# A change to a kernel

A Trainium2 kernel in Tile. Each change is traced through the code before it is run; then its result is given, and at the end why.

## The inputs

The reference program's inputs, by name, type and shape:

~~~text
L0_attn_x: float32 [32, 512, 256]
L0_attn_dn_g: float32 [256]
L0_attn_dn_b: float32 [256]
L0_attn_gates_w: float32 [256, 768]
L0_attn_gates_b: float32 [768]
L0_attn_lr_w: float32 [256, 1]
L0_attn_lr_b: float32 [1]
L0_attn_out_w: float32 [256, 256]
L0_attn_out_b: float32 [256]
L0_attn_mn_g: float32 [256]
L0_attn_mn_b: float32 [256]
L0_attn_w1: float32 [256, 256]
L0_attn_b1: float32 [256]
L0_attn_w2: float32 [256, 256]
L0_attn_b2: float32 [256]
L0_ffn_w_gate: int32 [768, 256]
L0_ffn_w_up: int32 [768, 256]
L0_ffn_w_down: int32 [256, 768]
~~~

## The kernel

This version passes the check below. Lines that stand in the diff are not repeated here, as marked.

~~~python
from contextlib import ExitStack
import concourse.bass as bass
import concourse.tile as tile
from concourse import mybir
from concourse.bass import ts
from concourse.masks import make_identity
from concourse._compat import with_exitstack
F32 = mybir.dt.float32
I32 = mybir.dt.int32
AF = mybir.ActivationFunctionType
ALU = mybir.AluOpType
AX = mybir.AxisListType
P = 128
B = 32
EPS = 1e-5
WSCALE = 1.0 / 127.0
@with_exitstack
def kernel_body(
    ctx: ExitStack,
    tc: tile.TileContext,
    x: bass.AP,
    dn_g: bass.AP,
    dn_b: bass.AP,
    gates_w: bass.AP,
    gates_b: bass.AP,
    lr_w: bass.AP,
    lr_b: bass.AP,
    out_w: bass.AP,
    out_b: bass.AP,
    mn_g: bass.AP,
    mn_b: bass.AP,
    w1: bass.AP,
    b1: bass.AP,
    w2: bass.AP,
    b2: bass.AP,
    w_gate: bass.AP,
    w_up: bass.AP,
    w_down: bass.AP,
    out: bass.AP,
):
    nc = tc.nc
    N, T, C = x.shape
    HID = w_gate.shape[0]
    NT = T // P
    NF = C // P
    NH = HID // P
    NB = P // B
    NS = 2
# ... lines 49 to 58 stand in the diff
    low = const.tile([P, len(LEVELS), P], F32)
    nc.gpsimd.memset(low, 0.0)
    for l, s in enumerate(LEVELS):
        nb = P // (2 * s)
        first = low[:, l, :].rearrange("p (a h r) -> p a h r", a=nb, h=2)[:, :, 0, :]
        nc.gpsimd.memset(first, 1.0)
        nc.gpsimd.affine_select(
            out=first, in_=first, pattern=[[-2 * s, nb], [0, s]],
            compare_op=ALU.is_ge, fill=0.0, base=-s, channel_multiplier=1,
        )
        nc.gpsimd.affine_select(
            out=first, in_=first, pattern=[[2 * s, nb], [0, s]],
            compare_op=ALU.is_ge, fill=0.0, base=2 * s - 1, channel_multiplier=-1,
        )
    own = const.tile([P, CQ, B], F32)
    nc.gpsimd.memset(own, 0.0)
    for q in range(NQ):
        mine = own[q * (P // NQ) : (q + 1) * (P // NQ), :, :]
        nc.gpsimd.affine_select(
            out=mine, in_=mine, pattern=[[-1, CQ], [1, B]],
            compare_op=ALU.not_equal, fill=1.0, base=-q * CQ, channel_multiplier=0,
        )
    NY = 2
    ybase = []
    for i in range(NY):
        t = const.tile([P, NT, P], F32, name=f"ybase{i}")
        nc.gpsimd.memset(t, 0.0)
        ybase.append(t)
    xpool = ctx.enter_context(tc.tile_pool(name="xpool", bufs=4))
    wk = ctx.enter_context(tc.tile_pool(name="wk", bufs=2))
    small = ctx.enter_context(tc.tile_pool(name="small", bufs=4))
    dram = ctx.enter_context(tc.tile_pool(name="dram", bufs=2, space=bass.MemoryType.DRAM))
# ... lines 91 to 108 stand in the diff
        nc.sync.dma_start(t, src.rearrange("(c p) o -> p c o", p=P))
# ... lines 110 to 183 stand in the diff
                        pp[:, m, :], lhsT=leftT[:, o, ts(m, P)], rhs=right[:, o, :],
# ... lines 185 to 213 stand in the diff
    def dequant(src, dst, name):
        rows, cols = src.shape
        nr, ncl = rows // P, cols // P
        k = 1024 // cols
        for r0 in range(0, nr, k):
            m = min(k, nr - r0)
            wi = wk.tile([P, m, cols], I32, tag="h", name=f"{name}_i{r0}")
            nc.sync.dma_start(
                wi, src[r0 * P : (r0 + m) * P].rearrange("(r p) c -> p r c", p=P)
            )
            wf = wk.tile([P, m, cols], F32, tag="hT", name=f"{name}_f{r0}")
            nc.vector.tensor_scalar(wf, wi, WSCALE, None, ALU.mult)
            for cc in range(ncl):
                pt = ps_t.tile([P, 512], F32, tag="tp", name=f"{name}_t{cc}_{r0}")
                for r in range(m):
                    nc.tensor.transpose(pt[:, ts(r, P)], wf[:, r, ts(cc, P)], ident)
                nc.scalar.copy(dst[:, cc, r0 * P : (r0 + m) * P], pt[:, : m * P])
    def stats(src, tag):
        st = small.tile([P, NT, nc.vector.BN_STATS_DIM], F32, tag="bnst", name=f"bnst_{tag}")
        mv = small.tile([P, NT, nc.vector.BN_AGGR_DIM], F32, tag="bnmv", name=f"bnmv_{tag}")
# ... lines 234 to 244 stand in the diff
        rsqrt(r, ve)
        h = wk.tile([P, NT, C], F32, tag="h", name=f"h_{tag}")
        for c in range(NT):
            nc.vector.tensor_scalar(
                h[:, c, :], src[:, c, :], mv[:, c, 0:1], r[:, c : c + 1],
# ... lines 250 to 255 stand in the diff
            for c in range(NT):
                nc.tensor.transpose(pt[:, ts(c, P)], src[:, c, ts(f, P)], ident)
            if gain is None:
                nc.scalar.copy(dst[:, f, :], pt)
            else:
                nc.scalar.activation(
# ... lines 262 to 288 stand in the diff
            nc.scalar.activation(
# ... lines 290 to 311 stand in the diff
            nc.vector.tensor_tensor_reduce(
# ... lines 313 to 359 stand in the diff
        diag = flat[:, 0 : B * B : B + 1]
        di = small.tile([P, B], F32, tag="di", name=f"di_{g}", bufs=2)
        nc.vector.reciprocal(di, diag)
        ndi = small.tile([P, B], F32, tag="ndi", name=f"ndi_{g}", bufs=2)
        nc.vector.tensor_scalar(ndi, di, -1.0, None, ALU.mult)
        nc.vector.tensor_tensor(
            blocks, blocks, ndi.unsqueeze(2).to_broadcast([P, B, B]), ALU.mult
        )
# ... lines 368 to 373 stand in the diff
                t[:, :, : i + 1], xc[:, :, : i + 1],
# ... lines 375 to 398 stand in the diff
                nc.tensor.matmul(
                    pw[:, b, :], lhsT=s.gd[:, b, :], rhs=xi[:, b, :], start=True, stop=True
                )
            wi = wk.tile([P, NT, P], F32, tag="wi", name=f"wi_{n}_{sz}")
            nc.vector.tensor_tensor(wi, pw, spread(low[:, l, :]), ALU.mult)
            yield
            py = ps_a.tile([P, NT, P], F32, tag="mm", name=f"py_{n}_{sz}")
            for b in range(NT):
                nc.tensor.matmul(
                    py[:, b, :], lhsT=wi[:, b, :], rhs=yi[:, b, :], start=True, stop=True
                )
            yn = wk.tile([P, NT, P], F32, tag="yi", name=f"yi_{n}_{sz}", bufs=3)
            nc.vector.tensor_tensor(yn, yi, py, ALU.subtract)
            yi = yn
            yield
            if l < len(LEVELS) - 1:
                pt = ps_t.tile([P, NT, P], F32, tag="tp", name=f"pxi_{n}_{sz}")
                for b in range(NT):
                    nc.tensor.transpose(pt[:, b, :], yi[:, b, :], ident)
                xi = wk.tile([P, NT, P], F32, tag="xi", name=f"xi_{n}_{2 * sz}")
# ... lines 419 to 425 stand in the diff
                nc.vector.tensor_scalar(rhs, s.a[:, 0, :], s.kn[:, 0:1], None, ALU.mult)
            else:
                pr = ps_a.tile([P, C], F32, tag="mm", name=f"pr_{n}_{i}")
                for j in range(i):
                    nc.tensor.matmul(
                        pr, lhsT=s.go[j][:, ts(i - j - 1, P)], rhs=p_[:, j, :],
                        start=(j == 0), stop=(j == i - 1),
                    )
                nc.vector.scalar_tensor_tensor(
# ... lines 435 to 546 stand in the diff
def kernel(**inputs):
    import numpy as _np
    import concourse.bacc as _bacc
    import concourse.tile as _tile
    from concourse import mybir as _mybir
    from concourse.bass_utils import run_bass_kernel_spmd as _run
    nc = _bacc.Bacc("TRN2", target_bir_lowering=False, num_devices=1)
    arrays, args = {}, []
    for name in _INS:
        a = _np.ascontiguousarray(inputs[name])
        arrays[f"in_{name}_dram"] = a
        args.append(nc.dram_tensor(f"in_{name}_dram", a.shape, _mybir.dt.from_np(a.dtype), kind="ExternalInput").ap())
    for i, (shape, dtype) in enumerate(_OUTS):
        dt = _mybir.dt.from_np(_np.dtype(dtype))
        args.append(nc.dram_tensor(f"out_{i}_dram", shape, dt, kind="ExternalOutput").ap())
    with _tile.TileContext(nc) as tc:
        kernel_body(tc, *args)
    r = _run(nc, [arrays], core_ids=[0])
    got = tuple(r.results[0][f"out_{i}_dram"] for i in range(len(_OUTS)))
    return got[0]
~~~

## The check

Each version is built for the chip and then run in the instruction-level simulator with its race detector on. The run must end, and the outputs must be finite and agree with the reference within bounds. A version can fail by a data race, a semaphore race, a deadlock, NaN or inf, wrong values, a read of memory that it has not written, or a refusal by the build. The simulator fills memory that was never written with NaN and refuses most reads of bytes that still belong to an earlier tile. Tile gives a tile its slot at its first write; tiles of one tag take their slots in the order in which the code first writes them, while other ready work may be reordered; a deadlock over slots is found when the kernel is built.

## Change 1, to the kernel above

~~~diff
--- before.py
+++ after.py
@@ -49,10 +49,11 @@
     NQ = P // (NS * NB * NT)
     CQ = B // NQ
     LEVELS = [32, 64]
+    N_SOLVE = 4
     const = ctx.enter_context(tc.tile_pool(name="const", bufs=1))
     ident = const.tile([P, P], F32)
     make_identity(nc, ident)
-    half = const.tile([P, NT], F32)
+    half = const.tile([P, NS * NT], F32)
     nc.gpsimd.memset(half, 0.5)
     neghalf = const.tile([P, 2 * NT], F32)
     nc.gpsimd.memset(neghalf, -0.5)
@@ -91,18 +92,34 @@
     ps_t = ctx.enter_context(tc.tile_pool(name="ps_t", bufs=2, space=bass.MemoryType.PSUM))
     ps_a = ctx.enter_context(tc.tile_pool(name="ps_a", bufs=3, space=bass.MemoryType.PSUM))
     ps_f = ctx.enter_context(tc.tile_pool(name="ps_f", bufs=3, space=bass.MemoryType.PSUM))
-    def load_x(n):
-        xt = xpool.tile([P, NT, C], F32, tag="x", name=f"x_{n}")
+    def load_x(n, why="first"):
+        xt = xpool.tile([P, NT, C], F32, tag="x", name=f"x_{why}_{n}")
         nc.sync.dma_start(xt, x[n].rearrange("(c p) d -> p c d", p=P))
         return xt
-    x_tiles = {n: load_x(n) for n in range(min(NS, N))}
+    def queue(i):
+        return (nc.sync, nc.scalar)[i % 2]
+    sides = []
+    class Side:
+        def __init__(self, gen, steps, cols):
+            self.gen, self.rate, self.owed = gen, steps / cols, 0.0
+            self.over = False
+            sides.append(self)
+        def run(self, cols):
+            self.owed += cols * self.rate
+            while self.owed >= 1.0 and not self.over:
+                self.owed -= 1.0
+                self.over = next(self.gen, self) is self
+        def finish(self):
+            for _ in self.gen:
+                pass
+            self.over = True
+            sides.remove(self)
+    def spend(cols):
+        for side in sides:
+            side.run(cols)
     def by_feature(src, name):
         t = const.tile([P, src.shape[0] // P], F32, tag=name, name=name)
-        nc.sync.dma_start(t, src.rearrange("(c p) -> p c", p=P))
-        return t
-    def over_partitions(src, name, pool=const):
-        t = pool.tile([P, src.shape[0]], F32, tag=name, name=name)
-        nc.sync.dma_start(t, src.partition_broadcast(P))
+        nc.scalar.dma_start(t, src.rearrange("(c p) -> p c", p=P))
         return t
     def matrix(src, name):
         t = const.tile([P, src.shape[0] // P, src.shape[1]], F32, tag=name, name=name)
@@ -110,74 +127,86 @@
         return t
     GC = 3 * C + 1
     LAST = P - 1
+    CUTS = [(C, 2 * C), (0, C), (2 * C, GC)]
     wa = const.tile([P, NF, C], F32, name="wa")
     lT = const.tile([P, NF, C], F32, name="lT")
     rv = const.tile([P, NF, C], F32, name="rv")
     wl = const.tile([P, C], F32, name="wl")
     obrow = const.tile([P, C], F32, name="obrow")
-    def fold_gates():
-        dng = by_feature(dn_g, "dng")
-        dnb = by_feature(dn_b, "dnb")
-        gw = []
-        for f in range(NF):
-            t = wk.tile([P, GC], F32, tag="a", name=f"gw{f}", bufs=4)
-            nc.sync.dma_start(t[:, 0 : 3 * C], gates_w[f * P : (f + 1) * P, :])
-            nc.sync.dma_start(t[:, 3 * C : GC], lr_w[f * P : (f + 1) * P, :])
-            gw.append(t)
-        gb = wk.tile([1, GC], F32, tag="h0", name="gb", bufs=4)
-        nc.sync.dma_start(gb[:, 0 : 3 * C], gates_b.unsqueeze(0))
-        nc.sync.dma_start(gb[:, 3 * C : GC], lr_b.unsqueeze(0))
-        wlast = wk.tile([P, GC], F32, tag="h0", name="wlast", bufs=4)
-        nc.sync.dma_start(wlast[:, 0 : 3 * C], gates_w[C - 1].partition_broadcast(P))
-        nc.sync.dma_start(wlast[:, 3 * C : GC], lr_w[C - 1].partition_broadcast(P))
-        glast = const.tile([P, 1], F32, name="glast")
-        nc.sync.dma_start(glast, dn_g[C - 1 : C].partition_broadcast(P))
-        ow = wk.tile([P, NF, C], F32, tag="hid", name="ow", bufs=NH + 1)
-        nc.sync.dma_start(ow, out_w.rearrange("(c p) o -> p c o", p=P))
-        obs = wk.tile([P, C], F32, tag="rhs", name="obs", bufs=3)
-        nc.sync.dma_start(obs, out_b.partition_broadcast(P))
-        nc.vector.tensor_scalar(obrow, obs, ident[:, LAST:P], None, ALU.mult)
-        put = wk.tile([P, NF, P], F32, tag="rhs", name="put", bufs=3)
-        nc.gpsimd.memset(put, 0.0)
-        nc.vector.tensor_copy(put[:, :, LAST:P], dnb.unsqueeze(2))
-        cuts = [(0, 512), (512, GC)]
-        biases = []
-        for lo_, hi_ in cuts:
-            pb = ps_a.tile([P, 512], F32, tag="mm", name=f"pbias_{lo_}")
+    sel = const.tile([1, P], F32, name="sel")
+    nc.gpsimd.memset(sel, 0.0)
+    nc.gpsimd.memset(sel[:, LAST:P], 1.0)
+    class Gates:
+        def __init__(self):
+            self.gw = [
+                wk.tile([P, GC], F32, tag="a", name=f"gw{f}", bufs=4) for f in range(NF)
+            ]
+            self.gb = wk.tile([1, GC], F32, tag="h0", name="gb", bufs=4)
+            self.wlast = wk.tile([P, GC], F32, tag="h0", name="wlast", bufs=4)
+            self.wt = [wk.tile([P, GC], F32, tag="dp", name=f"wt{f}") for f in range(NF)]
+            self.load(*CUTS[0])
+            self.dng = by_feature(dn_g, "dng")
+            self.dnb = by_feature(dn_b, "dnb")
+            self.glast = const.tile([P, 1], F32, name="glast")
+            nc.scalar.dma_start(self.glast, dn_g[C - 1 : C].partition_broadcast(P))
+            self.put = wk.tile([P, NF, P], F32, tag="rhs", name="put", bufs=3)
+            nc.gpsimd.memset(self.put, 0.0)
+            nc.vector.tensor_copy(self.put[:, :, LAST:P], self.dnb.unsqueeze(2))
+        def load(self, lo_, hi_):
+            top = min(hi_, 3 * C)
+            for f in range(NF):
+                nc.scalar.dma_start(
+                    self.gw[f][:, lo_:top], gates_w[f * P : (f + 1) * P, lo_:top]
+                )
+            nc.scalar.dma_start(self.gb[:, lo_:top], gates_b[lo_:top].unsqueeze(0))
+            nc.scalar.dma_start(
+                self.wlast[:, lo_:top], gates_w[C - 1, lo_:top].partition_broadcast(P)
+            )
+            if hi_ > top:
+                for f in range(NF):
+                    nc.scalar.dma_start(self.gw[f][:, top:hi_], lr_w[f * P : (f + 1) * P, :])
+                nc.scalar.dma_start(self.gb[:, top:hi_], lr_b.unsqueeze(0))
+                nc.scalar.dma_start(
+                    self.wlast[:, top:hi_], lr_w[C - 1].partition_broadcast(P)
+                )
+        def fold(self, lo_, hi_):
+            cut = slice(lo_, hi_)
+            pb = ps_f.tile([P, 512], F32, tag="mm", name=f"pbias_{lo_}")
+            pb = pb[:, : hi_ - lo_]
             for f in range(NF):
                 nc.tensor.matmul(
-                    pb[:, : hi_ - lo_], lhsT=put[:, f, :], rhs=gw[f][:, lo_:hi_],
+                    pb, lhsT=self.put[:, f, :], rhs=self.gw[f][:, cut],
                     start=(f == 0), stop=False,
                 )
-            nc.tensor.matmul(
-                pb[:, : hi_ - lo_], lhsT=sel, rhs=gb[:, lo_:hi_], start=False, stop=True
-            )
-            biases.append(pb)
-        nc.vector.tensor_scalar(wlast, wlast, glast, None, ALU.mult)
-        wt = []
-        for f in range(NF):
-            nc.vector.tensor_scalar(gw[f], gw[f], dng[:, f : f + 1], None, ALU.mult)
-            t = wk.tile([P, GC], F32, tag="aT", name=f"wt{f}", bufs=4)
-            nc.vector.tensor_tensor(t, gw[f], wlast, ALU.subtract)
-            wt.append(t)
-        for (lo_, hi_), pb in zip(cuts, biases):
+            nc.tensor.matmul(pb, lhsT=sel, rhs=self.gb[:, cut], start=False, stop=True)
+            nc.vector.tensor_scalar(
+                self.wlast[:, cut], self.wlast[:, cut], self.glast, None, ALU.mult
+            )
+            for f in range(NF):
+                nc.vector.scalar_tensor_tensor(
+                    out=self.wt[f][:, cut], in0=self.gw[f][:, cut],
+                    scalar=self.dng[:, f : f + 1], in1=self.wlast[:, cut],
+                    op0=ALU.mult, op1=ALU.subtract,
+                )
             nc.vector.tensor_tensor(
-                wt[NF - 1][:, lo_:hi_], wt[NF - 1][:, lo_:hi_], pb[:, : hi_ - lo_], ALU.add
-            )
-        for f in range(NF):
-            nc.scalar.copy(wa[:, f, :], wt[f][:, C : 2 * C])
-        def turned(lo_, name):
+                self.wt[NF - 1][:, cut], self.wt[NF - 1][:, cut], pb, ALU.add
+            )
+        def keys(self):
+            self.fold(*CUTS[0])
+            for f in range(NF):
+                nc.scalar.copy(wa[:, f, :], self.wt[f][:, C : 2 * C])
+        def turned(self, lo_, name):
             dst = wk.tile([P, NF, C], F32, tag="hid", name=name, bufs=NH + 1)
             for o in range(NF):
                 pt = ps_t.tile([P, 512], F32, tag="tp", name=f"p{name}_{o}")
                 for f in range(NF):
                     nc.tensor.transpose(
-                        pt[:, ts(f, P)], wt[f][:, lo_ + o * P : lo_ + (o + 1) * P], ident
+                        pt[:, ts(f, P)], self.wt[f][:, lo_ + o * P : lo_ + (o + 1) * P], ident
                     )
                 nc.scalar.copy(dst[:, o, :], pt[:, :C])
             return dst
-        def product(dst, leftT, right, name):
-            pp = ps_a.tile([P, NF, C], F32, tag="mm", name=f"p{name}")
+        def product(self, dst, leftT, right, name):
+            pp = ps_f.tile([P, NF, C], F32, tag="mm", name=f"p{name}")
             for m in range(NF):
                 for o in range(NF):
                     nc.tensor.matmul(
@@ -185,29 +214,34 @@
                         start=(o == 0), stop=(o == NF - 1),
                     )
             nc.scalar.copy(dst, pp)
-        kT_ = turned(C, "wkT")
-        qT_ = turned(0, "wqT")
-        product(lT, kT_, qT_, "lT")
-        vT_ = turned(2 * C, "wvT")
-        product(rv, vT_, ow, "rv")
-        ones = wk.tile([P, P], F32, tag="xt", name="ones")
-        nc.gpsimd.memset(ones, 1.0)
-        spread_ = wk.tile([P, NF, P], F32, tag="xc", name="spread")
-        pl = ps_a.tile([P, C], F32, tag="mm", name="pwl")
-        for f in range(NF):
-            nc.vector.tensor_scalar(spread_[:, f, :], ident, wt[f][:, 3 * C : GC], None, ALU.mult)
-            nc.tensor.matmul(pl[:, ts(f, P)], lhsT=ones, rhs=spread_[:, f, :], start=True, stop=True)
-        nc.scalar.copy(wl, pl)
-    sel = const.tile([1, P], F32, name="sel")
-    nc.gpsimd.memset(sel, 0.0)
-    nc.gpsimd.memset(sel[:, LAST:P], 1.0)
-    fold_gates()
-    w1s = matrix(w1, "w1s")
-    b1s = by_feature(b1, "b1s")
-    mng = by_feature(mn_g, "mng")
-    mnb = by_feature(mn_b, "mnb")
-    w2s = matrix(w2, "w2s")
-    b2s = over_partitions(b2, "b2s")
+        def rest(self):
+            self.fold(*CUTS[1])
+            self.fold(*CUTS[2])
+            kT_ = self.turned(C, "wkT")
+            qT_ = self.turned(0, "wqT")
+            vT_ = self.turned(2 * C, "wvT")
+            self.product(lT, kT_, qT_, "lT")
+            self.product(rv, vT_, self.ow, "rv")
+            ones = wk.tile([P, P], F32, tag="xt", name="ones")
+            nc.gpsimd.memset(ones, 1.0)
+            spread_ = wk.tile([P, NF, P], F32, tag="xc", name="spread")
+            pl = ps_f.tile([P, C], F32, tag="mm", name="pwl")
+            for f in range(NF):
+                nc.vector.tensor_scalar(
+                    spread_[:, f, :], ident, self.wt[f][:, 3 * C : GC], None, ALU.mult
+                )
+                nc.tensor.matmul(
+                    pl[:, ts(f, P)], lhsT=ones, rhs=spread_[:, f, :], start=True, stop=True
+                )
+            nc.scalar.copy(wl, pl)
+        def load_rest(self):
+            self.load(*CUTS[1])
+            self.load(*CUTS[2])
+            self.ow = wk.tile([P, NF, C], F32, tag="hid", name="ow", bufs=NH + 1)
+            nc.scalar.dma_start(self.ow, out_w.rearrange("(c p) o -> p c o", p=P))
+            obs = wk.tile([P, C], F32, tag="rhs", name="obs", bufs=3)
+            nc.scalar.dma_start(obs, out_b.partition_broadcast(P))
+            nc.vector.tensor_scalar(obrow, obs, ident[:, LAST:P], None, ALU.mult)
     wgT = const.tile([P, NF, HID], F32, name="wgT")
     wuT = const.tile([P, NF, HID], F32, name="wuT")
     wdT = const.tile([P, NH, C], F32, name="wdT")
@@ -234,11 +268,12 @@
         for c in range(NT):
             nc.vector.bn_stats(st[:, c, :], src[:, c, :])
             nc.vector.bn_aggr(mv[:, c, :], st[:, c, :])
+            yield
         return mv
     def rsqrt(dst, src):
         nc.gpsimd.tensor_tensor(dst, src, neghalf[:, : src.shape[1]], ALU.pow)
     def layernorm(src, tag):
-        mv = stats(src, tag)
+        mv = yield from stats(src, tag)
         ve = small.tile([P, NT], F32, tag="ve", name=f"ve_{tag}")
         nc.vector.tensor_scalar(ve, mv[:, :, 1], EPS, None, ALU.add)
         r = small.tile([P, NT], F32, tag="r", name=f"r_{tag}")
@@ -250,6 +285,12 @@
                 ALU.subtract, ALU.mult,
             )
         return h
+    def all_of(gen):
+        while True:
+            try:
+                next(gen)
+            except StopIteration as e:
+                return e.value
     def to_features(src, dst, tag, gain=None, shift=None):
         for f in range(NF):
             pt = ps_t.tile([P, 512], F32, tag="tp", name=f"tp_{tag}_{f}")
@@ -262,27 +303,28 @@
                     dst[:, f, :], pt, AF.Identity,
                     bias=shift[:, f : f + 1], scale=gain[:, f : f + 1],
                 )
+        spend(T)
         return dst
     def spread(m):
         return m.unsqueeze(1).to_broadcast([P, NT, P])
     class Seq:
-        pass
-    def gram(n, given, slot):
-        s = Seq()
-        s.n, s.x = n, x_tiles.pop(n)
-        mv = stats(s.x, f"a{n}")
+        def __init__(self, n):
+            self.n = n
+            self.gd = None
+    def normalized(s):
+        n = s.n
+        mv = yield from stats(s.x, f"a{n}")
         vv = small.tile([P, 2 * NT], F32, tag="vv", name=f"vv_{n}")
         nc.vector.tensor_scalar(vv[:, :NT], mv[:, :, 1], EPS, None, ALU.add)
-        rc = small.tile([P, NT], F32, tag="rc", name=f"rc_{n}")
-        nc.vector.reciprocal(rc, vv[:, :NT])
-        nc.vector.tensor_tensor(vv[:, NT:], mv[:, :, 1], rc, ALU.mult)
-        nc.vector.tensor_scalar(vv[:, NT:], vv[:, NT:], EPS, None, ALU.add)
+        nc.vector.scalar_tensor_tensor(
+            out=vv[:, NT:], in0=vv[:, :NT], scalar=EPS, in1=mv[:, :, 1],
+            op0=ALU.mult, op1=ALU.add,
+        )
         rr = small.tile([P, 2 * NT], F32, tag="rr", name=f"rr_{n}")
         rsqrt(rr, vv)
-        r12 = small.tile([P, NT], F32, tag="r12", name=f"r12_{n}")
-        nc.vector.tensor_tensor(r12, rr[:, :NT], rr[:, NT:], ALU.mult)
         nm = small.tile([P, NT], F32, tag="nm", name=f"nm_{n}")
         nc.vector.tensor_scalar(nm, mv[:, :, 0], -1.0, None, ALU.mult)
+        yield
         s.h0 = wk.tile([P, NT, C], F32, tag="h0", name=f"h0_{n}", bufs=4)
         left = small.tile([P, NT], F32, tag="left", name=f"left_{n}")
         for c in range(NT):
@@ -290,22 +332,23 @@
                 s.h0[:, c, :], s.x[:, c, :], AF.Identity, bias=nm[:, c : c + 1], scale=1.0,
                 accum_out=left[:, c : c + 1],
             )
+            yield
         nc.vector.tensor_scalar(left, left, 1.0 / C, None, ALU.mult)
         s.a = wk.tile([P, NT, C], F32, tag="a", name=f"a_{n}", bufs=4)
         nc.gpsimd.memset(s.a[:, :, C - 1 : C], 1.0)
         for c in range(NT):
             nc.vector.tensor_scalar(
-                s.a[:, c, : C - 1], s.h0[:, c, : C - 1], left[:, c : c + 1], r12[:, c : c + 1],
-                ALU.subtract, ALU.mult,
-            )
+                s.a[:, c, : C - 1], s.h0[:, c, : C - 1], left[:, c : c + 1],
+                rr[:, NT + c : NT + c + 1], ALU.subtract, ALU.mult,
+            )
+            yield
         for c in range(NT):
-            nc.gpsimd.tensor_scalar(
-                s.h0[:, c, :], s.h0[:, c, :], left[:, c : c + 1], rr[:, c : c + 1],
-                ALU.subtract, ALU.mult,
-            )
-        nc.gpsimd.tensor_tensor(s.x, s.x, b2s.unsqueeze(1).to_broadcast([P, NT, C]), ALU.add)
-        s.aT = wk.tile([P, NF, T], F32, tag="aT", name=f"aT_{n}", bufs=4)
-        to_features(s.a, s.aT, f"a{n}")
+            nc.scalar.activation(
+                s.h0[:, c, :], s.h0[:, c, :], AF.Copy, scale=rr[:, c : c + 1]
+            )
+            yield
+    def rates(s):
+        n = s.n
         s.lr = small.tile([P, NT], F32, tag="lr", name=f"lr_{n}", bufs=5)
         for c in range(NT):
             junk = wk.tile([P, C], F32, tag="junk", name=f"jl_{n}_{c}", bufs=1)
@@ -313,47 +356,65 @@
                 out=junk, in0=s.a[:, c, :], in1=wl, scale=1.0, scalar=0.0,
                 op0=ALU.mult, op1=ALU.add, accum_out=s.lr[:, c : c + 1],
             )
-        kT = wk.tile([P, NF, T], F32, tag="kT", name=f"kT_{n}", bufs=1)
-        for o in range(NF):
-            pk = ps_a.tile([P, 512], F32, tag="mm", name=f"pk_{n}_{o}")
-            for f in range(NF):
-                nc.tensor.matmul(
-                    pk, lhsT=wa[:, f, ts(o, P)], rhs=s.aT[:, f, :],
-                    start=(f == 0), stop=(f == NF - 1),
-                )
-            nc.scalar.copy(kT[:, o, :], pk)
-        s.gd = wk.tile([P, NT, P], F32, tag="gd", name=f"gd_{n}", bufs=3)
-        s.go = {}
-        ss = small.tile([P, NT], F32, tag="ss", name=f"ss_{n}")
-        for j in range(NT):
-            w = (NT - j) * P
-            pg = ps_a.tile([P, 512], F32, tag="mm", name=f"pg_{n}_{j}")
-            for f in range(NF):
-                nc.tensor.matmul(
-                    pg[:, :w], lhsT=kT[:, f, ts(j, P)], rhs=kT[:, f, j * P :],
-                    start=(f == 0), stop=(f == NF - 1),
-                )
-            nc.scalar.copy(s.gd[:, j, :], pg[:, 0:P])
-            if j < NT - 1:
-                s.go[j] = wk.tile([P, w - P], F32, tag=f"go{j}", name=f"go_{n}_{j}", bufs=3)
-                nc.vector.tensor_copy(s.go[j], pg[:, P:w])
+            yield
+    def to_keys(s):
+        s.aT = wk.tile([P, NF, T], F32, tag="aT", name=f"aT_{s.n}", bufs=3)
+        to_features(s.a, s.aT, f"a{s.n}")
+    def keys(s, o):
+        n = s.n
+        if o == 0:
+            s.kT = wk.tile([P, NF, T], F32, tag="kT", name=f"kT_{n}", bufs=2)
+        pk = ps_a.tile([P, 512], F32, tag="mm", name=f"pk_{n}_{o}")
+        for f in range(NF):
+            nc.tensor.matmul(
+                pk, lhsT=wa[:, f, ts(o, P)], rhs=s.aT[:, f, :],
+                start=(f == 0), stop=(f == NF - 1),
+            )
+        nc.scalar.copy(s.kT[:, o, :], pk)
+        spend(NF * 512)
+    def gram(s, j):
+        n = s.n
+        if j == 0:
+            s.gd = wk.tile([P, NT, P], F32, tag="gd", name=f"gd_{n}", bufs=2)
+            s.go = {}
+        w = (NT - j) * P
+        pg = ps_a.tile([P, 512], F32, tag="mm", name=f"pg_{n}_{j}")
+        for f in range(NF):
+            nc.tensor.matmul(
+                pg[:, :w], lhsT=s.kT[:, f, ts(j, P)], rhs=s.kT[:, f, j * P :],
+                start=(f == 0), stop=(f == NF - 1),
+            )
+        nc.scalar.copy(s.gd[:, j, :], pg[:, 0:P])
+        if j < NT - 1:
+            s.go[j] = wk.tile([P, w - P], F32, tag=f"go{j}", name=f"go_{n}_{j}", bufs=2)
+            nc.vector.tensor_copy(s.go[j], pg[:, P:w])
+        spend(NF * w)
+    def give(s, given, slot):
         for i in range(NB):
             rows = slice(i * B, (i + 1) * B)
-            nc.sync.dma_start(given[slot, i].rearrange("b r c -> r b c"), s.gd[rows, :, rows])
-        for j in range(NT):
-            junk = wk.tile([P, C], F32, tag="junk", name=f"js_{n}_{j}", bufs=1)
-            nc.vector.tensor_tensor_reduce(
-                out=junk[:, :P], in0=s.gd[:, j, :], in1=ident, scale=1.0, scalar=0.0,
-                op0=ALU.mult, op1=ALU.add, accum_out=ss[:, j : j + 1],
-            )
-        s.kn = small.tile([P, NT], F32, tag="kn", name=f"kn_{n}", bufs=5)
-        nc.gpsimd.tensor_tensor(s.kn, ss, half, ALU.pow)
-        return s
+            queue(i).dma_start(given[slot, i].rearrange("b r c -> r b c"), s.gd[rows, :, rows])
+    def norms(g, seqs):
+        ss = small.tile([P, NS, NT], F32, tag="ss", name=f"ss_{g}", bufs=2)
+        for slot, s in enumerate(seqs):
+            for j in range(NT):
+                junk = wk.tile([P, C], F32, tag="junk", name=f"js_{s.n}_{j}", bufs=1)
+                nc.vector.tensor_tensor_reduce(
+                    out=junk[:, :P], in0=s.gd[:, j, :], in1=ident, scale=1.0, scalar=0.0,
+                    op0=ALU.mult, op1=ALU.add, accum_out=ss[:, slot, j : j + 1],
+                )
+                yield
+        kn = small.tile([P, NS, NT], F32, tag="kn", name=f"kn_{g}", bufs=2)
+        nc.gpsimd.tensor_tensor(
+            kn.rearrange("p s t -> p (s t)"), ss.rearrange("p s t -> p (s t)"), half, ALU.pow
+        )
+        for slot, s in enumerate(seqs):
+            s.kn = kn[:, slot, :]
+        yield
     def invert(g, given, seqs):
         blocks = wk.tile([P, B, B], F32, tag="blocks", name=f"blocks_{g}", bufs=1)
         rows = P // NQ
         for q in range(NQ):
-            nc.sync.dma_start(
+            queue(q).dma_start(
                 blocks[q * rows : (q + 1) * rows], given.rearrange("s i b r c -> (s i b) r c")
             )
         flat = blocks.rearrange("p i j -> p (i j)")
@@ -368,6 +429,7 @@
         nc.vector.memset(diag, 1.0)
         xc = wk.tile([P, CQ, B], F32, tag="xc", name=f"xc_{g}")
         nc.vector.tensor_tensor(xc, own, di.unsqueeze(1).to_broadcast([P, CQ, B]), ALU.mult)
+        yield
         for i in range(1, B):
             t = wk.tile([P, CQ, B], F32, tag="xt", name=f"xt_{g}_{i}")
             nc.vector.tensor_tensor(
@@ -375,24 +437,25 @@
                 blocks[:, i, : i + 1].unsqueeze(1).to_broadcast([P, CQ, i + 1]), ALU.mult,
             )
             nc.vector.tensor_reduce(xc[:, :, i], t[:, :, : i + 1], axis=AX.X, op=ALU.add)
-        found = dram.tile([NS * NB, B, NT, B], F32, tag="found", name=f"found_{g}")
+            yield
+        found = dram.tile([NS, NB, NT, B, B], F32, tag="found", name=f"found_{g}")
         for q in range(NQ):
-            for b in range(NT):
-                nc.sync.dma_start(
-                    found[:, q * CQ : (q + 1) * CQ, b, :],
-                    xc[q * rows + b : (q + 1) * rows : NT, :, :],
-                )
+            queue(q).dma_start(
+                found.rearrange("s i b c r -> (s i b) c r")[:, q * CQ : (q + 1) * CQ, :],
+                xc[q * rows : (q + 1) * rows],
+            )
         for slot, s in enumerate(seqs):
             s.y = ybase[s.n % NY]
             for i in range(NB):
                 mine = slice(i * B, (i + 1) * B)
-                nc.sync.dma_start(s.y[mine, :, mine], found[slot * NB + i])
+                queue(i).dma_start(
+                    s.y[mine, :, mine], found[slot, i].rearrange("b c r -> c b r")
+                )
     def solve(s):
         n = s.n
         yi = s.y
         xi = wk.tile([P, NT, P], F32, tag="xi", name=f"xi_{n}_32")
         nc.vector.transpose(xi.rearrange("p b r -> p (b r)"), yi.rearrange("p b r -> p (b r)"))
-        yield
         for l, sz in enumerate(LEVELS):
             pw = ps_a.tile([P, NT, P], F32, tag="mm", name=f"pw_{n}_{sz}")
             for b in range(NT):
@@ -419,7 +482,7 @@
                 nc.scalar.copy(xi, pt)
                 yield
         p_ = wk.tile([P, NT - 1, C], F32, tag="p", name=f"p_{n}")
-        dp = wk.tile([P, NT, C], F32, tag="dp", name=f"dp_{n}")
+        s.dp = wk.tile([P, NT, C], F32, tag="dp", name=f"dp_{n}")
         for i in range(NT):
             rhs = wk.tile([P, C], F32, tag="rhs", name=f"rhs_{n}_{i}", bufs=3)
             if i == 0:
@@ -435,112 +498,254 @@
                     out=rhs, in0=s.a[:, i, :], scalar=s.kn[:, i : i + 1], in1=pr,
                     op0=ALU.mult, op1=ALU.subtract,
                 )
+                yield
             pu = ps_a.tile([P, C], F32, tag="mm", name=f"pu_{n}_{i}")
             nc.tensor.matmul(pu, lhsT=yi[:, i, :], rhs=rhs, start=True, stop=True)
             if i < NT - 1:
                 nc.scalar.copy(p_[:, i, :], pu)
-            nc.vector.tensor_scalar(dp[:, i, :], pu, s.lr[:, i : i + 1], None, ALU.mult)
-            yield
-        def contract(lhs, rhs, nk, name):
-            pp = ps_a.tile([P, NF, C], F32, tag="mm", name=f"p{name}_{n}")
+            nc.vector.tensor_scalar(s.dp[:, i, :], pu, s.lr[:, i : i + 1], None, ALU.mult)
+            yield
+    def contract(s, lhs, rhs, nk, name):
+        pp = ps_a.tile([P, NF, C], F32, tag="mm", name=f"p{name}_{s.n}")
+        for o in range(NF):
+            for c in range(nk):
+                nc.tensor.matmul(
+                    pp[:, o, :], lhsT=lhs[:, c, ts(o, P)], rhs=rhs[:, c, :],
+                    start=(c == 0), stop=(c == nk - 1),
+                )
+        spend(NF * nk * C)
+        return pp
+    def gather(s):
+        s.fT = wk.tile([P, NF, C], F32, tag="fz", name=f"fT_{s.n}", bufs=4)
+        nc.scalar.copy(s.fT, contract(s, s.dp, s.a, NT, "f"))
+    def through_values(s):
+        s.z = wk.tile([P, NF, C], F32, tag="fz", name=f"z_{s.n}", bufs=4)
+        nc.scalar.copy(s.z, contract(s, s.fT, rv, NF, "z"))
+    def through_keys(s):
+        pm = contract(s, lT, s.z, NF, "m")
+        s.m = wk.tile([P, NF, C], F32, tag="fz", name=f"m_{s.n}", bufs=4)
+        nc.scalar.copy(s.m[:, : NF - 1, :], pm[:, : NF - 1, :])
+        nc.vector.tensor_tensor(s.m[:, NF - 1, :], pm[:, NF - 1, :], obrow, ALU.add)
+    class Project:
+        def __init__(self, ps, acc, srcT, w, nk, tag):
+            self.ps, self.acc, self.srcT, self.w, self.nk, self.tag = ps, acc, srcT, w, nk, tag
+        def step(self, c):
+            if c % 2 == 0:
+                self.po = self.ps.tile([P, 2, C], F32, tag="mm", name=f"po_{self.tag}_{c}")
+            for f in range(self.nk):
+                src = self.srcT[f] if isinstance(self.srcT, list) else self.srcT[:, f, :]
+                nc.tensor.matmul(
+                    self.po[:, c % 2, :], lhsT=src[:, ts(c, P)], rhs=self.w[:, f, :],
+                    start=(f == 0), stop=(f == self.nk - 1),
+                )
+            if c % 2 == 1:
+                both = self.acc[:, c - 1 : c + 1, :]
+                nc.vector.tensor_tensor(both, both, self.po, ALU.add)
+            spend(self.nk * C)
+    def answer(s):
+        return Project(ps_a, s.h0, s.aT, s.m, NF, f"d{s.n}")
+    def before_mlp(s):
+        n = s.n
+        s.h = all_of(layernorm(s.h0, f"m{n}"))
+        s.acc = s.xb
+        nc.vector.tensor_tensor(s.acc, s.acc, s.h0, ALU.add)
+    def reload(s):
+        s.xb = load_x(s.n, "again")
+        nc.vector.tensor_tensor(
+            s.xb, s.xb, b2s.unsqueeze(1).to_broadcast([P, NT, C]), ALU.add
+        )
+    def mlp_turn(s):
+        s.hT = wk.tile([P, NF, T], F32, tag="hT", name=f"hT_m{s.n}")
+        to_features(s.h, s.hT, f"m{s.n}", mng, mnb)
+    def mlp_in(s, o):
+        n = s.n
+        if o == 0:
+            s.act = wk.tile([P, NF, T], F32, tag="act", name=f"act_{n}", bufs=2)
+        pa = ps_f.tile([P, 512], F32, tag="mm", name=f"pa_{n}_{o}")
+        for f in range(NF):
+            nc.tensor.matmul(
+                pa, lhsT=w1s[:, f, ts(o, P)], rhs=s.hT[:, f, :],
+                start=(f == 0), stop=(f == NF - 1),
+            )
+        nc.scalar.activation(s.act[:, o, :], pa, AF.Relu, bias=b1s[:, o : o + 1], scale=1.0)
+        spend(NF * 512)
+    def mlp_out(s, half_):
+        if half_ == 0:
+            s.project = Project(ps_f, s.acc, s.act, w2s, NF, f"m{s.n}")
+        for c in (2 * half_, 2 * half_ + 1):
+            s.project.step(c)
+        if half_ == 1:
+            s.h = all_of(layernorm(s.acc, f"f{s.n}"))
+    def gated_turn(s):
+        s.hT = wk.tile([P, NF, T], F32, tag="hT", name=f"hT_f{s.n}")
+        to_features(s.h, s.hT, f"f{s.n}")
+        s.hid = []
+    def gate(s, o):
+        pg = ps_f.tile([P, 512], F32, tag="mm", name=f"pgate_{s.n}_{o}")
+        for f in range(NF):
+            nc.tensor.matmul(
+                pg, lhsT=wgT[:, f, ts(o, P)], rhs=s.hT[:, f, :],
+                start=(f == 0), stop=(f == NF - 1),
+            )
+        g = wk.tile([P, T], F32, tag="hid", name=f"hid_{s.n}_{o}", bufs=NH + 1)
+        nc.scalar.activation(g, pg, AF.Silu)
+        s.hid.append(g)
+        spend(NF * 512)
+    def up(s, o):
+        pu = ps_f.tile([P, 512], F32, tag="mm", name=f"pup_{s.n}_{o}")
+        for f in range(NF):
+            nc.tensor.matmul(
+                pu, lhsT=wuT[:, f, ts(o, P)], rhs=s.hT[:, f, :],
+                start=(f == 0), stop=(f == NF - 1),
+            )
+        nc.vector.tensor_tensor(s.hid[o], s.hid[o], pu, ALU.mult)
+        spend(NF * 512)
+    def down(s, c):
+        if c == 0:
+            s.project = Project(ps_f, s.acc, s.hid, wdT, NH, f"f{s.n}")
+        s.project.step(c)
+        if c == NT - 1:
+            nc.sync.dma_start(out[s.n].rearrange("(c p) d -> p c d", p=P), s.acc)
+    def gated_units(s):
+        for o in range(NH):
+            yield lambda: gate(s, o)
+            yield lambda: up(s, o)
+        for c in range(NT):
+            yield lambda: down(s, c)
+    n_pairs = N // NS
+    pairs = [[Seq(g * NS + i) for i in range(NS)] for g in range(n_pairs)]
+    def prepare(seqs):
+        gens = [normalized(s) for s in seqs]
+        while gens:
+            for gen in list(gens):
+                if next(gen, gens) is gens:
+                    gens.remove(gen)
+                yield
+    def solution(seqs):
+        gens = [solve(s) for s in seqs]
+        while gens:
+            for gen in list(gens):
+                if next(gen, gens) is gens:
+                    gens.remove(gen)
+            yield
+    def gram_phase(g, new, old):
+        given = dram.tile([NS, NB, NT, B, B], F32, tag="given", name=f"given_{g}")
+        for s in new:
             for o in range(NF):
-                for c in range(nk):
-                    nc.tensor.matmul(
-                        pp[:, o, :], lhsT=lhs[:, c, ts(o, P)], rhs=rhs[:, c, :],
-                        start=(c == 0), stop=(c == nk - 1),
-                    )
-            return pp
-        pf = contract(dp, s.a, NT, "f")
-        fT = wk.tile([P, NF, C], F32, tag="fz", name=f"fT_{n}", bufs=4)
-        nc.scalar.copy(fT, pf)
-        yield
-        pz = contract(fT, rv, NF, "z")
-        z = wk.tile([P, NF, C], F32, tag="fz", name=f"z_{n}", bufs=4)
-        nc.scalar.copy(z, pz)
-        yield
-        pm = contract(lT, z, NF, "m")
-        m = wk.tile([P, NF, C], F32, tag="fz", name=f"m_{n}", bufs=4)
-        nc.scalar.copy(m[:, : NF - 1, :], pm[:, : NF - 1, :])
-        nc.vector.tensor_tensor(m[:, NF - 1, :], pm[:, NF - 1, :], obrow, ALU.add)
-        yield
-        project(ps_a, s.h0, s.aT, m, NF, f"d{n}")
-    def project(ps, acc, srcT, w, nk, tag):
-        for c0 in range(0, NT, 2):
-            po = ps.tile([P, 2, C], F32, tag="mm", name=f"po_{tag}_{c0}")
-            for c in range(2):
-                for f in range(nk):
-                    s = srcT[f] if isinstance(srcT, list) else srcT[:, f, :]
-                    nc.tensor.matmul(
-                        po[:, c, :], lhsT=s[:, ts(c0 + c, P)], rhs=w[:, f, :],
-                        start=(f == 0), stop=(f == nk - 1),
-                    )
-            nc.vector.tensor_tensor(
-                acc[:, c0 : c0 + 2, :], acc[:, c0 : c0 + 2, :], po, ALU.add
-            )
-    def feedforward(s):
-        n, xt, x1 = s.n, s.x, s.h0
-        h = layernorm(x1, f"m{n}")
-        nc.gpsimd.tensor_tensor(xt, xt, x1, ALU.add)
-        hT = wk.tile([P, NF, T], F32, tag="hT", name=f"hT_m{n}")
-        to_features(h, hT, f"m{n}", mng, mnb)
-        act = wk.tile([P, NF, T], F32, tag="act", name=f"act_{n}", bufs=1)
-        for o in range(NF):
-            pa = ps_f.tile([P, 512], F32, tag="mm", name=f"pa_{n}_{o}")
-            for f in range(NF):
-                nc.tensor.matmul(
-                    pa, lhsT=w1s[:, f, ts(o, P)], rhs=hT[:, f, :],
-                    start=(f == 0), stop=(f == NF - 1),
-                )
-            nc.scalar.activation(
-                act[:, o, :], pa, AF.Relu, bias=b1s[:, o : o + 1], scale=1.0
-            )
-        project(ps_f, xt, act, w2s, NF, f"m{n}")
-        h = layernorm(xt, f"f{n}")
-        hT = wk.tile([P, NF, T], F32, tag="hT", name=f"hT_f{n}")
-        to_features(h, hT, f"f{n}")
-        hid = []
-        for o in range(NH):
-            pg = ps_f.tile([P, 512], F32, tag="mm", name=f"pgate_{n}_{o}")
-            for f in range(NF):
-                nc.tensor.matmul(
-                    pg, lhsT=wgT[:, f, ts(o, P)], rhs=hT[:, f, :],
-                    start=(f == 0), stop=(f == NF - 1),
-                )
-            pu = ps_f.tile([P, 512], F32, tag="mm", name=f"pup_{n}_{o}")
-            for f in range(NF):
-                nc.tensor.matmul(
-                    pu, lhsT=wuT[:, f, ts(o, P)], rhs=hT[:, f, :],
-                    start=(f == 0), stop=(f == NF - 1),
-                )
-            g = wk.tile([P, T], F32, tag="hid", name=f"hid_{n}_{o}", bufs=NH + 1)
-            nc.scalar.activation(g, pg, AF.Silu)
-            nc.vector.tensor_tensor(g, g, pu, ALU.mult)
-            hid.append(g)
-        project(ps_f, xt, hid, wdT, NH, f"f{n}")
-        nc.sync.dma_start(out[n].rearrange("(c p) d -> p c d", p=P), xt)
-    def attention(g):
-        given = dram.tile([NS, NB, NT, B, B], F32, tag="given", name=f"given_{g}")
-        members = range(g * NS, (g + 1) * NS)
-        for n in members:
-            if n not in x_tiles:
-                x_tiles[n] = load_x(n)
-        seqs = [gram(n, given, slot) for slot, n in enumerate(members)]
-        invert(g, given, seqs)
-        chains = [solve(s) for s in seqs]
-        while chains:
-            chains = [c for c in chains if next(c, chains) is not chains]
-        return seqs
-    seqs = attention(0)
-    dequant(w_gate, wgT, "wg")
-    dequant(w_up, wuT, "wu")
-    dequant(w_down, wdT, "wd")
-    for g in range(N // NS):
-        if g + 1 < N // NS:
-            later = attention(g + 1)
+                keys(s, o)
+        if old:
+            mlp_turn(old[0])
+        gram(new[0], 0)
+        gram(new[0], 1)
+        if old:
+            mlp_turn(old[1])
+        gram(new[0], 2)
+        gram(new[0], 3)
+        give(new[0], given, 0)
+        gram(new[1], 0)
+        gram(new[1], 1)
+        if old:
+            mlp_in(old[0], 0)
+            mlp_in(old[0], 1)
+        gram(new[1], 2)
+        gram(new[1], 3)
+        give(new[1], given, 1)
+        return given
+    def mlp_phase(old):
+        mlp_out(old[0], 0)
+        mlp_out(old[0], 1)
+        mlp_in(old[1], 0)
+        mlp_in(old[1], 1)
+        mlp_out(old[1], 0)
+        gated_turn(old[0])
+        mlp_out(old[1], 1)
+    def values_phase(seqs, following):
         for s in seqs:
-            feedforward(s)
-        if g + 1 < N // NS:
-            seqs = later
+            gather(s)
+        for s in seqs:
+            through_values(s)
+        for s in seqs:
+            through_keys(s)
+        for i, s in enumerate(seqs):
+            pr = answer(s)
+            for c in range(NT):
+                pr.step(c)
+                if following and i == NS - 1 and c % 2 == 1:
+                    to_keys(following[c // 2])
+            before_mlp(s)
+    with tc.manual_schedule(engines={mybir.EngineType.PE, mybir.EngineType.DVE, mybir.EngineType.Activation}):
+        first = pairs[0]
+        for s in first:
+            s.x = load_x(s.n)
+        gates = Gates()
+        gates.load_rest()
+        for _ in prepare(first):
+            pass
+        to_keys(first[0])
+        gates.keys()
+        to_keys(first[1])
+        given = gram_phase(0, first, None)
+        w1s = matrix(w1, "w1s")
+        w2s = matrix(w2, "w2s")
+        b1s = by_feature(b1, "b1s")
+        mng = by_feature(mn_g, "mng")
+        mnb = by_feature(mn_b, "mnb")
+        b2s = const.tile([P, C], F32, name="b2s")
+        nc.scalar.dma_start(b2s, b2.partition_broadcast(P))
+        old = None
+        for g in range(n_pairs):
+            new = pairs[g]
+            following = pairs[g + 1] if g + 1 < n_pairs else None
+            if g > 0:
+                given = gram_phase(g, new, old)
+            kn_side = Side(norms(g, new), 9, 4 * 1024)
+            inv_side = Side(invert(g, given, new), 33, 20 * 1024)
+            lr_side = Side((x_ for s in new for x_ in rates(s)), 8, 16 * 1024)
+            if old:
+                mlp_phase(old)
+                units = gated_units(old[0])
+                for i, u in enumerate(units):
+                    u()
+                    if i == 7:
+                        gated_turn(old[1])
+                units = gated_units(old[1])
+                for _ in range(N_SOLVE):
+                    next(units)()
+            else:
+                gates.rest()
+                dequant(w_gate, wgT, "wg")
+                dequant(w_up, wuT, "wu")
+                dequant(w_down, wdT, "wd")
+                units = iter(())
+            for side in (kn_side, inv_side, lr_side):
+                side.finish()
+            if following:
+                for s in following:
+                    s.x = load_x(s.n)
+            for s in new:
+                reload(s)
+            prep = Side(prepare(following), 2 * 18, 14 * 1024) if following else None
+            for _ in solution(new):
+                u = next(units, None)
+                if u:
+                    u()
+            for u in units:
+                u()
+            if prep:
+                prep.finish()
+            values_phase(new, following)
+            old = new
+        for s in old:
+            mlp_turn(s)
+        mlp_in(old[0], 0)
+        mlp_in(old[0], 1)
+        mlp_phase(old)
+        for i, u in enumerate(gated_units(old[0])):
+            u()
+            if i == 7:
+                gated_turn(old[1])
+        for u in gated_units(old[1]):
+            u()
 _PARTS = ['x', 'dn_g', 'dn_b', 'gates_w', 'gates_b', 'lr_w', 'lr_b', 'out_w', 'out_b', 'mn_g', 'mn_b', 'w1', 'b1', 'w2', 'b2']
 _INS = ['L0_attn_' + p for p in _PARTS] + ['L0_ffn_w_gate', 'L0_ffn_w_up', 'L0_ffn_w_down']
 _OUTS = [((32, 512, 256), 'float32')]
~~~

### Trace

1. The diff in order.
   - `N_SOLVE = 4` is added, and `half` widens to NS*NT = 8 columns.
   - `load_x` gains `why` and keeps pool xpool, tag "x". `queue`, `Side` and `spend` are new, and `over_partitions` goes.
   - Gates becomes a class: `gw` on tag "a", `gb` and `wlast` on "h0", `wt` on "dp", `put` and `obs` on "rhs", `ow` and the turned matrices on "hid". Its PSUM comes from ps_f and ps_t.
   - `stats` and `layernorm` become generators, with `all_of` to drain them.
   - `gram` is split into normalized, rates, to_keys, keys, gram, give and norms. aT, gd and go lose a buffer; kT and act gain one.
   - The DRAM layout of `found` changes.
   - `solve` loses its tail, which becomes gather, through_values, through_keys and Project; `reload` is new, and `feedforward` becomes the feed-forward steps.
   - The driver runs under `tc.manual_schedule` for PE, DVE and Activation.

2. Shapes. `_OUTS` gives N=32, T=512, C=256, so NT=4, NF=2, NB=4, GC=769 and n_pairs=16. CUTS are (256,512), (0,256) and (512,769). The widest is 257 columns, which fits the 512-column `pb`. The `top` of the last cut is 768, so `lr_w` fills column 768. Every column of `gw`, `gb` and `wlast` is loaded before its `fold`.

3. Does the new normalization keep its values? The old product was rr0*rr1 = 1/sqrt((v+e)(v/(v+e)+e)), which is 1/sqrt(v+e(v+e)). The new `vv[:, NT:]` is (v+e)*e+v, whose rsqrt is the same. `h0` is no longer corrected by `left`, but it already has the mean removed, so only a rounding residue differs. The values agree.

4. Does `found` keep its meaning? The flat partition is (s i b), and xc holds (column, row) for it. It is stored through "(s i b) c r", with q choosing the column range. The reader takes `found[slot, i]` as "b c r -> c b r" into `s.y[mine, :, mine]`. The old code stored [s i, c, b, r] and read it directly, so both give c, b, r. This closes.

5. Generators. `spend` resumes the sides. Can a side resume itself? `normalized`, `invert`, `norms` and `rates` contain no `spend`, so no generator re-enters. At g=0 the `lr_side` first runs in `finish`, after `gates.rest()` has written `wl`. `finish` drains an exhausted generator harmlessly.

6. Tags with few buffers.
   - "dp" (2): `wt0` and `wt1` end in `rest`, before `s.dp`.
   - "a" (4): gw0, gw1, a0, a1, then a2 and a3 during solution 0, after `fold` of the last cut.
   - "aT" (3): aT_2 takes the third slot. aT_3 is written at c=3 of the second answer and takes aT_0's slot, whose last reader, the first answer, precedes it.
   - "hT" (2): hT_f0 follows `mlp_in(old[0],1)`, and hT_f1 (at i==7) follows `mlp_in(old[1],1)`.
   - "h" (2): h_f0 comes after `mlp_turn(old[0])`.
   - gd and go (2): last read in `solve`, before the next `gram_phase`.

   All of these are freed by code that stands earlier.

7. PSUM. The three pools, 2+3+3 bufs with one tag each of at most 2 KiB, fill the 8 banks that the Trainium skill gives. Each `Project` pair evacuates at odd c, before another `to_keys` starts. Accumulation groups inside a shared bank run one after another, each with its own `start`, so none is left open when the next clears bits.

8. xpool has `bufs=4`, tag "x". Walk the first trip, g=0.
   - x_first_0 takes A and x_first_1 takes B; `prepare(first)` reads both and they are free after it.
   - At the end of the sides, `following` loads x_first_2 into C and x_first_3 into D.
   - `reload` puts x_again_0 in A and x_again_1 in B.
   - `prep`, run in the solution and finished there, ends the reads of C and D.
   - `before_mlp` sets `s.acc = s.xb`, so A and B stay live as accumulators until `out[s.n]` is stored in `down(s, NT - 1)`.

   Four slots suffice here.

9. Does g=1 still fit? `old` is pair 0.
   - `gated_units(old[0])` runs completely, so the last `down` stores x_again_0 and A becomes free.
   - For old[1], `for _ in range(N_SOLVE): next(units)()` runs only gate 0, up 0, gate 1 and up 1. Its four `down` units come last in the generator, so x_again_1 still holds B as `s.acc`.
   - `following` then writes x_first_4 and x_first_5, into C and D. Their readers are in `prepare(following)`, whose Side is made two statements later.
   - `reload(new[0])` puts x_again_2 in A.
   - `reload(new[1])` needs a slot for x_again_3, and all four are held: x_first_4, x_first_5, x_again_2 and x_again_1.

10. Can one of the four be released without passing x_again_3?
   - x_again_1 needs the remaining `units`, whose `down` does `nc.vector.tensor_tensor(both, both, self.po, ALU.add)`.
   - x_first_4 and x_first_5 need `nc.vector.bn_stats` and the activations of `normalized`.
   - x_again_2 is freed only after later pairs of phases.

   All of these stand after `reload` in the code.

11. Could the scheduler let them overtake? The load of x_again_3 is on sync, which would not block the others by itself. But `reload` also issues `nc.vector.tensor_tensor(s.xb, s.xb, b2s..., ALU.add)`, and DVE is named in `tc.manual_schedule`, which by its name and engine list keeps that engine in code order. The add waits for the DMA, the DMA for a slot, and the slot for DVE work queued behind the add. The cycle is closed. The freedom to reorder other ready work does not cover DVE. How `manual_schedule` acts inside is not printed; its engine list is what this rests on.

12. Remaining places. SBUF: aT −4 KiB, gd −2 KiB, go −3 KiB against kT +4 KiB and act +4 KiB is no growth. `b2s` is loaded before the first `reload`. `AF.Copy` with a pointer scale and the DVE `scalar_tensor_tensor` have legal operands, and gpsimd touches no PSUM in the new lines.

13. Weighing. Values, layouts and the other tags close. The xpool count does not: five tiles are needed at g=1 against four slots, with the releasing work behind the blocked DVE add on every schedule that keeps DVE order. The forecast is a slot deadlock found when the kernel is built.

Verdict before the run: it deadlocks (chance of passing: 6 in 100).

### Result

The version deadlocked.

~~~text
DeadlockException: Deadlock detected!
Tile a_6_2587 (needed by I-2588, InstMemset from kernel.py::338) is waiting for a slot of tag 'a' of pool 'wk' (bufs=4); all of that tag's slots are held by a_2_874, a_3_878, a_4_1698, a_5_1702.
Tile x_again_3_1506 (needed by I-1507, InstDMACopy from kernel.py::97) is waiting for a slot of tag 'x' of pool 'xpool' (bufs=4); all of that tag's slots are held by x_again_1_682, x_again_2_1503, x_first_4_1499, x_first_5_1501.
If the tiles on a line above must be live at the same time, raise bufs= for their tag or give some of them another tag.
  line 767, in kernel: with _tile.TileContext(nc) as tc:
~~~

## Trying a fix

Step 9 of the trace already counted this fault: x_again_3 finds x_first_4, x_first_5, x_again_2 and x_again_1 in the four slots of tag "x". The tag "a" line for a_6 follows from it, because a_2 and a_3 are released by `gather`, which waits for the DVE work of `solve` queued behind the blocked add.

~~~diff
--- before.py
+++ after.py
@@ -723,6 +723,4 @@
                 for s in following:
                     s.x = load_x(s.n)
-            for s in new:
-                reload(s)
             prep = Side(prepare(following), 2 * 18, 14 * 1024) if following else None
             for _ in solution(new):
@@ -734,4 +732,6 @@
             if prep:
                 prep.finish()
+            for s in new:
+                reload(s)
             values_phase(new, following)
             old = new
~~~

After `prep.finish()` and the remaining `units`, x_first_4, x_first_5 and x_again_1 have their last uses earlier in the code, so x_again_2 and x_again_3 find slots. Before that only x_again_1 and the two x_first tiles are live. `s.xb` is first read in `before_mlp`, still later. No space is added. The tag "a" wait should go too, since `gather` is reached. The remaining risk is a fault after scheduling that the deadlock hid. Chance of passing: 86 in 100.

The patched version passed the check.

The run confirms that the patched version builds and passes; it was not run on a chip. The patch cures the fault for the check and gives up `reload`'s place before the solution in the code, and with it the early DVE add. The forecast's "`s.xb` is first read in `before_mlp`" is false: the add in `reload` reads it first. Raising xpool's `bufs` to 5 alone is no other place: its 4 KiB more per partition do not fit beside the other pools in the about 208 KiB; that was not run.

## Why change 1 failed

The rule comes from the slots and the code: a tile may be written when the tag is full only if the work that frees a slot does not depend on that write and does not stand behind it, or behind what waits on it, on an engine kept in code order. Before the change each sequence had one x tile from its load to its store, so two pairs in flight filled the four slots exactly, and `attention(g + 1)` never asked for a fifth.

On a chip. The build stops while the instructions are being ordered, so no program exists and nothing reaches a chip.

The trace in hindsight. The forecast was right, and steps 9 to 11 decided it.

Step 8 says "`prep`, run in the solution and finished there"; at g=0 `units` is `iter(())` and `solve` calls no `spend`, so prep runs wholly in `prep.finish()`, after the loop. Step 6 has the same slip, "a2 and a3 during solution 0": in code order they are written in that same call. Neither touches the count of five against four.

Step 11 rests on how `manual_schedule` orders DVE, which is not printed. The failing result agrees with it, but the message names no engine order. The patched version keeps all three engines in the list, so its pass shows that code order on them needs no fifth slot once `reload` stands later. The trace did not foresee the 'a' line; it is gone in the patched version, which agrees with its being a consequence.

To carry over. When a change reloads a tile earlier than its predecessors are released, count the live tiles of the tag at every kind of trip, not only the first. Then check whether the work that frees a slot waits for the new write, or stands behind something that waits for it on an engine kept in code order.
